# A change to a kernel

A Trainium2 kernel in raw Bass. Each change is traced through the code before it is run; then its result is given, and at the end why.

## The inputs

From the reference program:

~~~python
kernel_name = 'mk_gps_d1_gnn_r8_3ffd64'
~~~

The reference program's inputs, by name, type and shape:

~~~text
x: float32 [6250, 256]
src: int32 [106250]
dst: int32 [106250]
edge_weight: float32 [106250]
L0_gnn_weight: float32 [256, 256]
L0_mix_Wqkv: float32 [1536, 256]
L0_mix_Wout: float32 [256, 512]
L0_mix_bout: float32 [256]
L0_ffn_gate_w: float32 [256, 16]
L0_ffn_gate_b: float32 [16]
L0_ffn_w1: float32 [16, 256, 512]
L0_ffn_b1: float32 [16, 512]
L0_ffn_w2: float32 [16, 512, 256]
L0_ffn_b2: float32 [16, 256]
L0_ffn_gamma: float32 [256]
L0_ffn_beta: float32 [256]
~~~

## The kernel

This version passes the check below. Parts that the changes do not touch are left out, as marked.

~~~python
from contextlib import ExitStack
import concourse.bass as bass
from concourse import mybir
F32 = mybir.dt.float32
I32 = mybir.dt.int32
U32 = mybir.dt.uint32
ALU = mybir.AluOpType
ACT = mybir.ActivationFunctionType
AX = mybir.AxisListType
P = 128
N = 6250
D = 256
KD = D // P
CH = 7
NC = 7
NT = NC * CH
NP = NT * P
PADDED = NP - N
HEADS, DH = 8, 64
INNER = HEADS * DH
NJ = INNER // P
EPS = 1e-5
EDGES = 106250
GT = 4
BG = 2 * CH
BT = BG * GT
NB = -(-EDGES // (BT * P))
NG = NB * BG
ET = NB * BT
HG = CH
HB = BT // 2
RING = 14
W = 128
GW = 448
NW = NP // GW
E, F = 16, 512
FC = F // P
TS = 256
CA = 3
NA = CA * CH * P
B0 = NC
ROUNDS = NC - CA - 1
STARTS = [(B0, CA)] + [(B0 + 3 + 2 * i, CA + 1 + i) for i in range(ROUNDS)]
def expert_tiles(rows, multiple):
    return -(-((rows + E * (TS - 1)) // TS) // multiple) * multiple
SA = expert_tiles(2 * NA, 6)
PER = 6
LATE = SA - PER * ROUNDS
SB = expert_tiles(2 * (N - NA), 2)
NS = SA + SB
XROWS = [SA * TS, SB * TS + TS]
ZR = [-(-n // (NC * P)) for n in XROWS]
assert HB % RING == 0 and NB == B0 + 2 + 2 * ROUNDS
W1ROW = KD * F + FC
W2ROW = FC * D
W2BROW = W2ROW + D
LEAD = BG
def gps_layer(nc, x, src, dst, first_dst, edge_w, gnn_w, wkv, wq, wout, bout, gate_w, gate_b,
              w1b, w2b, gamma, beta, out):
    table = nc.dram_tensor("normed_rows", (NP, D), F32, kind="Internal").ap()
    xs = [nc.dram_tensor(f"rows_by_slot{i}", (NC * ZR[i] * P, D), F32, kind="Internal").ap() for i in range(2)]
    ys = [nc.dram_tensor(f"results_by_slot{i}", (XROWS[i], D), F32, kind="Internal").ap() for i in range(2)]
    with ExitStack() as ctx:
        def sb(name, shape, dt=F32):
            return ctx.enter_context(nc.sbuf_tensor(name, shape, dt))
        def sem(name):
            return ctx.enter_context(nc.semaphore(name))
        def sems(name, n):
            return [sem(f"{name}{i}") for i in range(n)]
# ... lines 70 to 72 left out
        S = sb("S", [P, RING, W])
        gnn_sb = sb("gnn_sb", [P, KD, D])
        M = sb("M", [P, KD, D])
        R = E * max(CA, NC - CA) * CH
        room = sb("room", [P, max(KD * 2 * INNER + 3 * NJ * D + NJ * P + 3 * 2 * INNER,
                                  2 * (W1ROW + W2BROW + FC * TS + 2 * D + KD * TS) + R)])
        def carve(space):
            at = [0]
            def take(*shape):
                n = 1
                for k in shape:
                    n *= k
                at[0] += n
                assert at[0] <= space.shape[1]
                piece = space[:, at[0] - n:at[0]]
                return piece if len(shape) == 1 else piece.rearrange("p (a b) -> p a b", a=shape[0])
            return take
# ... lines 90 to 137 left out
        cy = sb("cy", [P, D])
        etab = sb("etab", [1, NS], I32)
        taken = sb("taken", [1, NS], I32)
        small = sb("small", [P, 160])
        flag = sb("flag", [1, 1], I32)
# ... lines 143 to 158 left out
        ps = ctx.enter_context(nc.psum_tensor("ps", [P, 8, 512], F32))
# ... lines 160 to 192 left out
        t1_done = sem("t1_done")
        t1_copied = sem("t1_copied")
        m_done = sem("m_done")
        m_copied = sem("m_copied")
        x_again = sems("x_again", CH)
        x_biased = sem("x_biased")
        bad_found = sem("bad_found")
        bad_counted = sem("bad_counted")
        flag_ready = sem("flag_ready")
        gen_zeroed = sem("gen_zeroed")
        gen_idx_in = sem("gen_idx_in")
        gen_gathered = sems("gen_gathered", GT)
        gen_dst = sem("gen_dst")
        gen_selected = sem("gen_selected")
        gen_done = sem("gen_done")
        gen_added = sem("gen_added")
        agg_final = sem("agg_final")
        agg_staged = sem("agg_staged")
        layers_done = sem("layers_done")
        x2_done = sem("x2_done")
        y_bn = sem("y_bn")
        y_stats = sem("y_stats")
        y_std = sem("y_std")
        y_rstd = sem("y_rstd")
        y_normed = sem("y_normed")
        y_turned = sem("y_turned")
        y_copied = sem("y_copied")
        gate_done = sem("gate_done")
        logit_done = sem("logit_done")
        hot_done = sem("hot_done")
        ranked = sem("ranked")
        exp_in = sem("exp_in")
        exp_done = sem("exp_done")
        slots_done = sem("slots_done")
        zero_out = sem("zero_out")
        sidx_done = sem("sidx_done")
        row_ready = sem("row_ready")
        scattered = sems("scattered", CH)
        w1_in = sems("w1_in", 2)
        w2_in = sems("w2_in", 2)
        xg_in = sems("xg_in", 2)
        xg_turned = sem("xg_turned")
        xg_copied = sem("xg_copied")
        l1_done = sem("l1_done")
        relu_done = sem("relu_done")
        l2_done = sem("l2_done")
        y_done = sem("y_done")
        ys_out = sems("ys_out", 2)
        sidx_staged = sem("sidx_staged")
        a_picked = sem("a_picked")
        a_again = sem("a_again")
        a_stats = sem("a_stats")
        a_std = sem("a_std")
        a_rstd = sem("a_rstd")
        a_normed = sem("a_normed")
        a_summed = sem("a_summed")
        a_done = sem("a_done")
        a_out = sem("a_out")
        picked = sems("picked", CH)
        y_again = sem("y_again")
        summed = sem("summed")
        half_summed = sem("half_summed")
        f_stats = sem("f_stats")
        f_std = sem("f_std")
        f_rstd = sem("f_rstd")
        f_normed = sem("f_normed")
        f_done = sem("f_done")
        f_out = sems("f_out", CH)
        pool_past = sem("pool_past")
        dve_past = sem("dve_past")
        LEADERS = {"tensor": [group_done, gen_done, tile_turned, kv_done, dots_done, layers_done, gate_done,
                              y_turned, xg_turned, l1_done, l2_done],
                   "vector": [group_added, k_scaled, kv_var_done, x2_done, y_copied, logit_done, y_done,
                              gen_added, half_summed, summed],
                   "scalar": [v_copied, kv_squared, turned_copied, xg_copied, relu_done]}
        ahead = {s for group in LEADERS.values() for s in group}
        def wait(eng, s, n):
            eng.wait_ge(s, n + LEAD if s in ahead else n)
        def start_counters(eng, names):
            for s in names:
                eng.sem_inc(s, LEAD)
        def where_taken(eng, j, work, done, n, by=1):
            some = eng.value_load(taken[0:1, bass.ds(j, 1)], min_val=0, max_val=1)
            with eng.If(some > 0):
                work()
            with eng.Else():
                for s in done:
                    if n(s) is not None:
                        wait(eng, s, n(s))
                    eng.sem_inc(s, by)
        def before(j, s, each):
            return lambda _: None if isinstance(j, int) and j < 2 else each * (j - s)
        def prior(j):
            return 1 if j == 0 else 2
        def chunks(eng, first, last, body):
            with eng.Fori(first, last) as c:
                body(c)
        CONSTS = [(wkv_sb, wkv), (wq_sb, wq), (wout_sb, wout),
                  (gnn_sb[:, :, :], gnn_w), (ew[:, :], edge_w),
                  (gate_sb[:, :, :], gate_w), (src_sb[:, :], src), (dstrel[:, :].bitcast(I32), dst),
                  (base_i[:, :], first_dst.to_broadcast([P, NG])),
                  (bout_b[:, :], bout.to_broadcast([P, D])), (gamma_b[:, :], gamma.to_broadcast([P, D])),
                  (beta_b[:, :], beta.to_broadcast([P, D])), (gb_b[:, :], gate_b.to_broadcast([P, E]))]
        N_CONSTS = 16 * len(CONSTS)
        SHARE = [(BG * k // PER, BG * (k + 1) // PER) for k in range(PER)]
        J0 = SA - LATE
        block = ctx.enter_context(nc.Block())
        @block.sync
        def _(sp):
            def load_x(c):
                for j in range(CH):
                    if not isinstance(c, int):
                        sp.wait_ge(x_in[j], 16 * c)
                    q = c * CH + j
                    sp.dma_start(X2[:, bass.ds(q, 1), :].rearrange("p a d -> p (a d)"),
                                 x[bass.ds(q * P, P), :]).then_inc(x_in[j], 16)
            load_x(0)
            for o, i in CONSTS:
                sp.dma_start(o, i).then_inc(consts_in, 16)
            chunks(sp, 1, NC, load_x)
            def store_table(c):
                sp.wait_ge(normed, CH * c + CH)
                sp.dma_start(table[bass.ds(c * (CH * P), CH * P), :].rearrange("(j p) d -> p j d", p=P),
                             X2[:, bass.ds(c * CH, CH), :]).then_inc(table_out, 16)
            chunks(sp, 0, NC, store_table)
            sp.wait_ge(table_out, 16 * NC)
            sp.wait_ge(flag_ready, 1)
            bad = sp.value_load(flag[0:1, 0:1], min_val=0, max_val=P)
            with sp.If(bad > 0):
                with sp.Fori(0, NG) as g:
                    wait(sp, gen_done, g * NW)
                    sp.dma_start(idx_gen[:, :], src[:, bass.ds(g * GT, GT)]).then_inc(gen_idx_in, 16)
            def load_tile(c, j, again):
                q = c * CH + j
                wait(sp, tile_turned, q - CH + 1 + (NT if again else 0))
                sp.dma_start(tile_in[:, j, :], table[bass.ds(q * P, P), :]).then_inc(tile_loaded[j], 16)
                if again:
                    wait(sp, x2_done, q - CH + 1)
                    sp.dma_start(X2[:, bass.ds(q, 1), :].rearrange("p a d -> p (a d)"),
                                 x[bass.ds(q * P, P), :]).then_inc(x_again[j], 16)
            chunks(sp, 0, NC, lambda c: [load_tile(c, j, False) for j in range(CH)])
            chunks(sp, 0, CA, lambda c: [load_tile(c, j, True) for j in range(CH)])
            def load_rows(part, j, s):
                wait(sp, xg_turned, j - 1)
                sp.dma_start(xg[s], xs[part][bass.ds((j - SA * part) * TS, TS), :].rearrange("(h p) d -> p h d", p=P)).then_inc(xg_in[s], 16)
            def load_weights(j, s):
                def load():
                    e = sp.value_load(etab[0:1, bass.ds(j, 1)], min_val=0, max_val=E - 1)
                    wait(sp, relu_done, j - 1)
                    sp.dma_start(w1_sb[s], w1b[bass.ds(e, 1)].rearrange("a p w -> (a p) w")).then_inc(w1_in[s], 16)
                    wait(sp, y_done, j - 1)
                    sp.dma_start(w2_sb[s], w2b[bass.ds(e, 1)].rearrange("a p w -> (a p) w")).then_inc(w2_in[s], 16)
                where_taken(sp, j, load, (w1_in[s], w2_in[s]), before(j, s, 8), 16)
            def load_tiles(part, i, last=False, store=False):
                for s in range(2):
                    j = 2 * i + s
                    if not (last and s):
                        load_rows(part, j + 1, 1 - s)
                    load_weights(j, s)
                if store:
                    store_a(i - SA // 2 - 1)
            def store_a(q):
                sp.wait_ge(a_done, q + 1)
                sp.dma_start(out[bass.ds(q * P, P), :], cy[:]).then_inc(a_out, 16)
            sp.wait_ge(slots_done, 1)
            for j in range(CH):
                sp.wait_ge(scattered[j], 32 * CA)
            def load_round(i):
                for k in range(PER // 2):
                    load_tiles(0, i * (PER // 2) + k)
                for j in range(CH):
                    load_tile(CA + i, j, True)
            load_rows(0, 0, 0)
            chunks(sp, 0, ROUNDS, load_round)
            for j in range(CH):
                load_tile(NC - 1, j, True)
            chunks(sp, J0 // 2, SA // 2 - 1, lambda i: load_tiles(0, i))
            load_tiles(0, SA // 2 - 1, last=True)
            sp.wait_ge(slots_done, 2)
            for j in range(CH):
                sp.wait_ge(scattered[j], 32 * NC)
            load_rows(1, SA, 0)
            load_tiles(1, SA // 2)
            chunks(sp, SA // 2 + 1, SA // 2 + 1 + CA * CH, lambda i: load_tiles(1, i, store=True))
            for i in range(SA // 2 + 1 + CA * CH, NS // 2):
                load_tiles(1, i, last=(i == NS // 2 - 1))
            sp.wait_ge(a_out, 16 * CA * CH)
            def store_out(c):
                for j in range(CH):
                    q = c * CH + j
                    sp.wait_ge(f_done, q + 1 - CA * CH)
                    sp.dma_start(out[bass.ds(q * P, P), :], tile_in[:, j, :]).then_inc(f_out[j], 16)
            chunks(sp, CA, NC, store_out)
            for j in range(CH):
                sp.wait_ge(f_out[j], 16 * (NC - CA))
        @block.gpsimd
        def _(pool):
            pool.memset(ones[:], 1.0).then_inc(pool_consts, 1)
            pool.memset(eps_t[:], EPS).then_inc(pool_consts, 1)
            pool.memset(aggT[:, :, :], 0.0).then_inc(pool_consts, 1)
            pool.memset(bd, 0.0).then_inc(pool_consts, 1)
            pool.memset(zeros[:], 0.0).then_inc(pool_consts, 1)
            pool.iota(iota[:], [[1, GW]], base=0, channel_multiplier=0, allow_small_or_imprecise_dtypes=True).then_inc(pool_consts, 1)
            pool.wait_ge(pool_consts, 1)
            pool.affine_select(out=ident[:], in_=ones[:], compare_op=ALU.is_equal, fill=0.0, base=0,
                               pattern=[[-1, P]], channel_multiplier=1).then_inc(pool_consts, 1)
            pool.affine_select(out=upper[:], in_=ones[:], compare_op=ALU.is_gt, fill=0.0, base=0,
                               pattern=[[1, P]], channel_multiplier=-1).then_inc(pool_consts, 1)
            pool.iota(small[:, 128:129], [[0, 1]], base=0, channel_multiplier=1,
                      allow_small_or_imprecise_dtypes=True).then_inc(pool_consts, 1)
            pool.wait_ge(table_out, 16 * NC)
            pool.wait_ge(flag_ready, 1)
            bad = pool.value_load(flag[0:1, 0:1], min_val=0, max_val=P)
            with pool.If(bad > 0):
                with pool.Fori(0, NG) as g:
                    pool.wait_ge(gen_idx_in, 16 * (g + 1))
                    pool.sem_inc(pool_past)
                    for t in range(GT):
                        pool.indirect_dma_start(
                            out=ring[:, t, :], out_offset=None, in_=table,
                            in_offset=bass.IndirectOffsetOnAxis(ap=idx_gen[:, t:t + 1], axis=0),
                        ).then_inc(gen_gathered[t], 16)
                wait(pool, gen_done, NG * NW)
            def stage_idx(b, half):
                pool.tensor_copy(idx[:, half, :], src_sb[:, bass.ds(b * BT + half * HB, HB)]).then_inc(idx_staged, 1)
            pool.wait_ge(consts_in, N_CONSTS)
            stage_idx(0, 0)
            def gather_block(b, last=False):
                for m in range(BT):
                    half = m // HB
                    carries = False
                    if m % HB == 0:
                        pool.wait_ge(idx_staged, 2 * b + half + 1)
                        carries = True
                    if (m - RING) // GT != (m - 1 - RING) // GT:
                        wait(pool, group_done, b * BG + (m - RING) // GT + 1)
                        carries = True
                    if carries:
                        pool.sem_inc(pool_past)
                    if m % HB == RING and not (last and half):
                        stage_idx(b + half, 1 - half)
                    pool.indirect_dma_start(
                        out=ring[:, m % RING, :], out_offset=None, in_=table,
                        in_offset=bass.IndirectOffsetOnAxis(ap=idx[:, half, m % HB:m % HB + 1], axis=0),
                    ).then_inc(gathered[m % RING], 16)
            def scatter(part, c):
                if isinstance(c, int):
                    pool.wait_ge(slots_done, 1 if c == 0 else 2)
                if not (isinstance(c, int) and c == 0):
                    for j in range(CH):
                        pool.wait_ge(scattered[j], 32 * c)
                pool.sem_inc(pool_past)
                pool.tensor_copy(sidx[:, :, :], slot_i[:, :, bass.ds(c * CH, CH)]).then_inc(sidx_staged, 1)
                for j in range(CH):
                    if j == 0:
                        pool.wait_ge(sidx_staged, c + 1)
                    pool.wait_ge(row_ready, c * CH + j + 1)
                    pool.sem_inc(pool_past)
                    for k in range(2):
                        pool.indirect_dma_start(
                            out=xs[part], out_offset=bass.IndirectOffsetOnAxis(ap=sidx[:, k, j:j + 1], axis=0),
                            in_=ring[:, j, :], in_offset=None).then_inc(scattered[j], 16)
            chunks(pool, 0, B0 + 2, gather_block)
            pool.wait_ge(zero_out, 16 * (2 * NC + 1))
            scatter(0, 0)
            chunks(pool, 1, CA, lambda c: scatter(0, c))
            for j in range(CH):
                pool.wait_ge(scattered[j], 32 * CA)
            chunks(pool, B0 + 2, NB - 1, gather_block)
            gather_block(NB - 1, last=True)
            scatter(1, CA)
            chunks(pool, CA + 1, NC, lambda c: scatter(1, c))
            for s in range(2):
                pool.wait_ge(ys_out[s], 16 * (SA // 2))
            for j in range(CH):
                pool.wait_ge(scattered[j], 32 * NC)
            def pick_a(q):
                if not isinstance(q, int):
                    pool.wait_ge(a_picked, 32 * q)
                    pool.sem_inc(pool_past)
                pool.tensor_copy(sidx[:, :, 0:1], slot_i[:, :, bass.ds(q, 1)]).then_inc(sidx_staged, 1)
                pool.wait_ge(sidx_staged, NC + q + 1)
                wait(pool, a_summed, q)
                pool.sem_inc(pool_past)
                for k in range(2):
                    pool.indirect_dma_start(
                        out=ring[:, k, :], out_offset=None, in_=ys[0],
                        in_offset=bass.IndirectOffsetOnAxis(ap=sidx[:, k, 0:1], axis=0),
                    ).then_inc(a_picked, 16)
            pick_a(0)
            chunks(pool, 1, CA * CH, pick_a)
            pool.wait_ge(a_picked, 32 * CA * CH)
            pool.wait_ge(a_summed, CA * CH)
            for s in range(2):
                pool.wait_ge(ys_out[s], 16 * (NS // 2))
            def pick(c):
                if not isinstance(c, int):
                    for j in range(CH):
                        pool.wait_ge(picked[j], 32 * (c - CA))
                    pool.sem_inc(pool_past)
                pool.tensor_copy(sidx[:, :, :], slot_i[:, :, bass.ds(c * CH, CH)]).then_inc(sidx_staged, 1)
                for j in range(CH):
                    if j == 0:
                        pool.wait_ge(sidx_staged, NC + CA * CH + c - CA + 1)
                    wait(pool, summed, (c - CA) * CH + j - CH + 1)
                    pool.sem_inc(pool_past)
                    for k in range(2):
                        pool.indirect_dma_start(
                            out=ring[:, 2 * j + k, :], out_offset=None, in_=ys[1],
                            in_offset=bass.IndirectOffsetOnAxis(ap=sidx[:, k, j:j + 1], axis=0),
                        ).then_inc(picked[j], 16)
            pick(CA)
            chunks(pool, CA + 1, NC, pick)
        @block.scalar
        def _(act):
            start_counters(act, LEADERS["scalar"])
            act.wait_ge(pool_consts, 9)
            def norm_chunk(c):
                act.wait_ge(stats_done, c + 1)
                act.activation(rstd[:, bass.ds(c * CH, CH)], mv[:, bass.ds(c * CH, CH), 1], ACT.Sqrt,
                               bias=eps_t[:]).then_inc(std_done, 1)
                act.wait_ge(rstd_done, c + 1)
                for j in range(CH):
                    q = c * CH + j
                    act.activation(X2[:, bass.ds(q, 1), :], X2[:, bass.ds(q, 1), :], ACT.Identity,
                                   bias=nmr[:, bass.ds(q, 1)], scale=rstd[:, bass.ds(q, 1)]).then_inc(normed, 1)
            chunks(act, 0, NC, norm_chunk)
            def copy_turned(n, j):
                wait(act, tile_turned, n + 1)
                act.copy(tT[:, j % 2, :], tps).then_inc(turned_copied, 1)
            def kv_root(q, j):
                wait(act, kv_var_done, q + 1)
                act.activation(kv_var[:, j % 2, :], kv_var[:, j % 2, :], ACT.Sqrt, bias=eps_t[:],
                               scale=1.0 / DH).then_inc(kv_std_done, 1)
            def zero_slots(b):
                for rows, zr in zip(xs, ZR):
                    act.dma_start(rows[bass.ds(b * (zr * P), zr * P), :].rearrange("(p a) d -> p a d", p=P),
                                  zeros[:].unsqueeze(1).to_broadcast([P, zr, D])).then_inc(zero_out, 16)
            act.dma_start(ys[1][SB * TS:, :].rearrange("(p a) d -> p a d", p=P),
                          zeros[:].unsqueeze(1).to_broadcast([P, TS // P, D])).then_inc(zero_out, 16)
            def kv_tile(b, j, first):
                q = b * CH + j
                if j == 2:
                    zero_slots(b)
                wait(act, kv_done, q - prior(j) + 1)
                copy_turned(q, j)
                if not (first and j == 0):
                    kv_root(q - 1, (j - 1) % CH)
                wait(act, kv_done, q + 1)
# ... lines 542 to 545 left out
            for j in range(CH):
                kv_tile(0, j, True)
            chunks(act, 1, NC, lambda b: [kv_tile(b, j, False) for j in range(CH)])
            kv_root(NT - 1, CH - 1)
            act.wait_ge(t1_done, 1)
# ... lines 551 to 553 left out
            def layers(c1, c2):
                def normed_row(j):
                    q = c2 * CH + j
                    wait(act, y_turned, q - prior(j) + 1)
                    act.activation(yt[:, j % 2, :], X2[:, bass.ds(q, 1), :], ACT.Identity,
                                   bias=nmr[:, bass.ds(q, 1)], scale=rstd[:, bass.ds(q, 1)]).then_inc(y_normed, 1)
# ... lines 560 to 562 left out
                for j in range(CH):
                    if c1 is not None:
# ... lines 565 to 568 left out
                        copy_turned(NT + q, j)
                    if c2 is not None and j + 1 < CH:
                        normed_row(j + 1)
                if c1 is not None:
# ... lines 573 to 575 left out
            def row(out_ap, q):
                return act.activation(out_ap, X2[:, bass.ds(q, 1), :], ACT.Identity,
                                      bias=nmr[:, bass.ds(q, 1)], scale=rstd[:, bass.ds(q, 1)])
            def exp_part(part, c0, c1):
                act.wait_ge(exp_in, part + 1)
                p1 = prob[:, 1, c0 * CH:c1 * CH]
                act.activation(p1, p1, ACT.Exp).then_inc(exp_done, 1)
            def row_for_scatter(c, j):
                if not isinstance(c, int) or c > 0:
                    act.wait_ge(scattered[j], 32 * c)
                row(ring[:, j, :], c * CH + j).then_inc(row_ready, 1)
            def rows_chunk(c):
                for j in range(CH):
                    if isinstance(c, int):
                        wait(act, group_done, BG * (B0 + 2 if c == 0 else NB))
                    row_for_scatter(c, j)
            def xg_copy(j, s):
                wait(act, xg_turned, j + 1)
                act.copy(xgT[s], xgps.rearrange("p (k t) -> p k t", k=KD)).then_inc(xg_copied, 1)
            def store_y(j, s, part=1):
                wait(act, y_done, j + 1)
                act.dma_start(ys[part][bass.ds((j - SA * part) * TS, TS), :].rearrange("(h p) d -> p h d", p=P), yo[s]).then_inc(ys_out[s], 16)
            def moe_tile(j, s, first=False, last=False, part=1):
                def relu():
                    wait(act, l1_done, j + 1)
                    wait(act, l2_done, j - 1)
                    for f in range(FC):
                        r = act.activation(hT[s][:, f, :], wide[s][:, f * TS:(f + 1) * TS], ACT.Relu,
                                           bias=w1_sb[s][:, KD * F + f:KD * F + f + 1])
                    r.then_inc(relu_done, 1)
                if not last:
                    xg_copy(j + 1, 1 - s)
                where_taken(act, j, relu, (relu_done,), lambda _: j)
                if not first:
                    store_y(j - 1, 1 - s, part)
            layers(0, None)
            chunks(act, 1, CA, lambda c: layers(c, c - 1))
            layers(None, CA - 1)
            exp_part(0, 0, CA)
            rows_chunk(0)
            chunks(act, 1, CA, rows_chunk)
            def one_round(i, c2):
                xg_copy(PER * i, 0)
                for k in range(PER):
                    moe_tile(PER * i + k, k % 2, first=(k == 0), last=(k == PER - 1), part=0)
                store_y(PER * i + PER - 1, 1, part=0)
                layers(CA + i, c2)
            act.wait_ge(slots_done, 1)
            one_round(0, None)
            chunks(act, 1, ROUNDS, lambda i: one_round(i, CA + i - 1))
            layers(NC - 1, NC - 2)
            layers(None, NC - 1)
            xg_copy(J0, 0)
            exp_part(1, CA, NC)
            rows_chunk(CA)
            for j in range(J0, SA):
                moe_tile(j, j % 2, first=(j == J0), last=(j == SA - 1), part=0)
                n = 7 * (j - J0 - 5) // 2
                for i in range(max(n, 0), max(n + 4 - (j - J0) % 2, 0)):
                    if i < CH * (NC - CA - 1):
                        row_for_scatter(CA + 1 + i // CH, i % CH)
            store_y(SA - 1, 1, part=0)
            act.wait_ge(slots_done, 2)
            xg_copy(SA, 0)
            def again_a(q):
                row(ay[:], q).then_inc(a_again, 1)
            def finish_a(q):
                act.wait_ge(a_stats, q + 1)
                act.activation(small[:, 48:49], mvc[:, 0, 1:2], ACT.Sqrt, bias=eps_t[:]).then_inc(a_std, 1)
                if not isinstance(q, int):
                    act.wait_ge(a_out, 16 * q)
                act.wait_ge(a_rstd, q + 1)
                act.activation(cy[:], ay[:], ACT.Identity, bias=small[:, 50:51], scale=small[:, 49:50]).then_inc(a_normed, 1)
            def moe_a(i, first=False):
                q = i - SA // 2
                moe_tile(2 * i, 0, first=first)
                again_a(q)
                moe_tile(2 * i + 1, 1)
                finish_a(q)
            moe_a(SA // 2, first=True)
            chunks(act, SA // 2 + 1, SA // 2 + CA * CH, moe_a)
            for j in range(SA + 2 * CA * CH, NS):
                moe_tile(j, j % 2, last=(j == NS - 1))
            store_y(NS - 1, 1)
            def out_chunk(c):
                for j in range(CH):
# ... lines 662 to 675 left out
        def _(dve):
# ... lines 677 to 733 left out
            dve.wait_ge(flag_ready, 1)
            bad = dve.value_load(flag[0:1, 0:1], min_val=0, max_val=P)
            with dve.If(bad > 0):
                dve.wait_ge(table_out, 16 * NC)
# ... lines 738 to 756 left out
            def select(h, g):
                wait(dve, group_done, h * HG + g - 2)
                for t in range(GT):
                    m = g * GT + t
                    ins = dve.tensor_scalar(S[:, m % RING, :], iota[:, 0:W], dstrel[:, bass.ds(h * HB + m, 1)],
                                            ew[:, bass.ds(h * HB + m, 1)], ALU.is_equal, ALU.mult)
                ins.then_inc(selected, 1)
            def add_group(h, g, n):
                G = h * HG + g
                start = dve.value_load(base_i[0:1, bass.ds(G, 1)], min_val=0, max_val=NP - W)
                wait(dve, group_done, G + 1)
                wait(dve, group_added, G)
                win = aggT[:, :, bass.ds(start, W)]
                dve.tensor_tensor(win, win, aggps[g % n % 2].rearrange("p (k n) -> p k n", k=KD),
                                  ALU.add).then_inc(group_added, 1)
            def kv_stats(q, j):
                wait(dve, kv_squared, q + 1)
                dve.tensor_reduce(kv_var[:, j % 2, :], sq.rearrange("p (h d) -> p h d", d=DH), AX.X,
                                  ALU.add).then_inc(kv_var_done, 1)
            def kv_recip(q, j):
                dve.wait_ge(kv_std_done, q + 1)
                dve.reciprocal(kv_r[:, :], kv_var[:, j % 2, :]).then_inc(kv_r_done, 1)
                dve.wait_ge(kv_r_done, 2 * q + 1)
                dve.tensor_tensor(kv_s[:, j % 2, :], kv_r[:, 0:HEADS], kv_r[:, HEADS:], ALU.mult).then_inc(kv_r_done, 1)
                dve.wait_ge(kv_r_done, 2 * q + 2)
                wait(dve, dots_done, q - prior(j) + 1)
                dve.tensor_tensor(ks[:, j % 2, :].rearrange("p (h d) -> p h d", d=DH),
                                  wide[j % 2][:, 0:INNER].rearrange("p (h d) -> p h d", d=DH),
                                  kv_s[:, j % 2, :].unsqueeze(2).to_broadcast([P, HEADS, DH]),
                                  ALU.mult).then_inc(k_scaled, 1)
            def kv_step(b, j, first):
                q = b * CH + j
                head = first and j == 0
                if not head:
                    add_group(2 * b, 2 * j - 1, BG)
                select(2 * b, 2 * j + 1)
                if not head:
                    kv_stats(q - 1, (j - 1) % CH)
                add_group(2 * b, 2 * j, BG)
                select(2 * b, 2 * j + 2)
                if not head:
                    kv_recip(q - 1, (j - 1) % CH)
            select(0, 0)
            for j in range(CH):
                kv_step(0, j, True)
            chunks(dve, 1, NC, lambda b: [kv_step(b, j, False) for j in range(CH)])
            kv_stats(NT - 1, CH - 1)
            kv_recip(NT - 1, CH - 1)
# ... lines 805 to 808 left out
            add_group(2 * B0, -1, BG)
            def layers(c1, c2, h=None, n=HG, selected_first=False):
                def group(g):
                    if g + 1 < n:
                        select(h, g + 1)
                    add_group(h, g, n)
                def logit(j):
                    wait(dve, gate_done, c2 * CH + j + 1)
                    dve.tensor_tensor(logits[:, j, :], wide[j % 2][:, 512:512 + E], gb_b[:], ALU.add).then_inc(logit_done, 1)
                if h is not None and not selected_first:
                    select(h, 0)
                for j in range(CH + 2):
                    if c1 is not None and j < CH:
                        dve.wait_ge(x_again[j], 16 * (c1 + 1))
                        row = X2[:, bass.ds(c1 * CH + j, 1), :].rearrange("p a d -> p (a d)")
                        dve.tensor_tensor(row, row, bout_b[:], ALU.add).then_inc(x_biased, 1)
                    if h is not None and j < CH:
                        for g in range(j * n // CH, (j + 1) * n // CH):
                            group(g)
                    if c2 is not None and j < CH:
                        wait(dve, y_turned, c2 * CH + j + 1)
                        wait(dve, gate_done, c2 * CH + j - prior(j) + 1)
                        dve.tensor_copy(yT[:, j % 2, :], yps).then_inc(y_copied, 1)
                    if c1 is not None:
# ... lines 833 to 838 left out
                        if j >= 2:
                            wait(dve, x2_done, q - 1)
                            dve.sem_inc(dve_past)
                            dve.bn_stats(bn[:, j - 2, :], X2[:, bass.ds(q - 2, 1), :].rearrange("p a d -> p (a d)"))
                    if c2 is not None and 1 <= j <= CH:
                        logit(j - 1)
                dve.drain()
# ... lines 846 to 861 left out
                if c1 is not None:
# ... lines 863 to 866 left out
                    dve.scalar_tensor_tensor(out=nmr[:, cols], in0=mv[:, cols, 0], scalar=-1.0, in1=rstd[:, cols],
                                             op0=ALU.mult, op1=ALU.mult).then_inc(y_rstd, 1)
            def route(part, c0, c1, tile0, n_tiles, bank, beside):
                nt = (c1 - c0) * CH
                cols = slice(c0 * CH, c1 * CH)
# ... lines 872 to 890 left out
                dve.tensor_tensor(hs, h1, h2, ALU.add).then_inc(hot_done, 1)
                dve.wait_ge(ranked, part + 1)
                dve.tensor_copy(tot[:, 0:E * nt], ps[:, bank + 1, 0:E * nt])
                dve.drain()
# ... lines 895 to 953 left out
                dve.drain()
                dve.tensor_scalar(etab[:, tile0:tile0 + n_tiles], row, float(E - 1), None, ALU.min)
                dve.tensor_scalar(taken[:, tile0:tile0 + n_tiles], row, float(E), None, ALU.is_lt)
                beside(6)
                dve.wait_ge(exp_done, part + 1)
                dve.tensor_scalar(prob[:, 0, cols], prob[:, 1, cols], 1.0, None, ALU.add)
                dve.drain()
# ... lines 961 to 964 left out
            def moe_y(j, s):
                wait(dve, l2_done, j + 1)
                dve.wait_ge(w2_in[s], 8 * (j + 2 - s))
                if not (isinstance(j, int) and j < 2):
                    dve.wait_ge(ys_out[s], 8 * (j - s))
                dve.tensor_tensor(yo[s], outps.rearrange("p (h d) -> p h d", h=2),
                                  w2_sb[s][:, W2ROW:].unsqueeze(1).to_broadcast([P, 2, D]), ALU.add).then_inc(y_done, 1)
            layers(0, None, 2 * B0, selected_first=True)
            chunks(dve, 1, CA, lambda c: layers(c, c - 1, 2 * B0 + c))
            layers(None, CA - 1)
            def edges_beside(g):
                select(2 * B0 + CA, g)
                if g:
                    add_group(2 * B0 + CA, g - 1, HG)
            route(0, 0, CA, 0, SA, 4, edges_beside)
            add_group(2 * B0 + CA, HG - 1, HG)
            def one_round(i, c2):
                h = 2 * B0 + CA + 1 + 4 * i
                for k in range(PER):
                    for g in range(*SHARE[k]):
                        select(h, g)
                        if g:
                            add_group(h, g - 1, BG)
                    if k:
                        moe_y(PER * i + k - 1, (k - 1) % 2)
                add_group(h, BG - 1, BG)
                moe_y(PER * i + PER - 1, 1)
                layers(CA + i, c2, h + 2, BG)
            one_round(0, None)
            chunks(dve, 1, ROUNDS, lambda i: one_round(i, CA + i - 1))
            layers(NC - 1, NC - 2)
            layers(None, NC - 1)
            LATE_Y = {1: J0, 4: J0 + 1, 6: J0 + 2}
            def experts_beside(n):
                if n in LATE_Y:
                    moe_y(LATE_Y[n], LATE_Y[n] % 2)
            route(1, CA, NC, SA, SB, 0, experts_beside)
            for j in range(J0 + len(LATE_Y), SA):
                moe_y(j, j % 2)
            def finish_a(q, part):
                row = X2[:, bass.ds(q, 1), :].rearrange("p a d -> p (a d)")
                if part == 0:
                    dve.wait_ge(a_picked, 32 * (q + 1))
                    dve.wait_ge(a_again, q + 1)
# ... lines 1009 to 1018 left out
                else:
# ... lines 1020 to 1027 left out
                    dve.tensor_tensor(cy[:], cy[:], row, ALU.add).then_inc(a_done, 1)
            def moe_a(i, first=False):
                q = i - SA // 2
                if not first:
                    moe_y(2 * i - 1, 1)
                finish_a(q, 0)
                moe_y(2 * i, 0)
                finish_a(q, 1)
            moe_a(SA // 2, first=True)
            chunks(dve, SA // 2 + 1, SA // 2 + CA * CH, moe_a)
            for j in range(SA + 2 * CA * CH - 1, NS):
                moe_y(j, j % 2)
            def out_chunk(c):
                def weigh(j, k):
                    q = c * CH + j
                    if k == 0:
                        dve.wait_ge(picked[j], 32 * (c - CA + 1))
                        dve.wait_ge(y_again, q + 1 - CA * CH)
                    else:
                        wait(dve, half_summed, q + 1 - CA * CH)
                    dve.scalar_tensor_tensor(out=tile_in[:, j, :], in0=ring[:, 2 * j + k, :],
                                             scalar=prob[:, k, bass.ds(q, 1)], in1=tile_in[:, j, :],
                                             op0=ALU.mult, op1=ALU.add).then_inc((half_summed, summed)[k], 1)
# ... lines 1051 to 1081 left out
        def _(pe):
            start_counters(pe, LEADERS["tensor"])
            def edge_group(h, g):
                G = h * HG + g
                pe.wait_ge(selected, G + 1)
                wait(pe, group_added, G if g == 0 else G - 1)
                for t in range(GT):
                    m = g * GT + t
                    pe.wait_ge(gathered[m % RING], 16 * (h * (HB // RING) + m // RING + 1))
                    for f in range(KD):
                        mm = pe.matmul(aggps[g % 2][:, f * W:(f + 1) * W], ring[:, m % RING, f * P:(f + 1) * P],
                                       S[:, m % RING, :], start=(t == 0 and f == 0), stop=(t == GT - 1),
                                       skip_group_check=True)
                mm.then_inc(group_done, 1)
            def turn(n, c, j, passes):
                pe.wait_ge(tile_loaded[j], 16 * (c + 1 + passes * NC))
                wait(pe, turned_copied, n)
                for k in range(KD):
                    mm = pe.transpose(tps[:, k * P:(k + 1) * P], tile_in[:, j, k * P:(k + 1) * P], ident[:])
                mm.then_inc(tile_turned, 1)
            def kv_mm(q, j):
                wait(pe, turned_copied, q + 1)
                wait(pe, k_scaled, q - prior(j) + 1)
                wait(pe, v_copied, q - prior(j) + 1)
                for h in range(2):
                    for k in range(KD):
                        mm = pe.matmul(wide[j % 2][:, h * 512:(h + 1) * 512], tT[:, j % 2, k * P:(k + 1) * P],
                                       wkv_sb[:, k, h * 512:(h + 1) * 512], start=(k == 0), stop=(k == KD - 1))
                mm.then_inc(kv_done, 1)
            def dots(q, j, first):
                wait(pe, k_scaled, q + 1)
                wait(pe, v_copied, q + 1)
                for a in range(NJ):
                    mm = pe.matmul(dotps[:, a, :], vs[:, j % 2, a * P:(a + 1) * P], ks[:, j % 2, a * P:(a + 1) * P],
                                   start=(first and a == 0), stop=False, skip_group_check=True)
                mm.then_inc(dots_done, 1)
            def kv_step(b, j, first):
                q = b * CH + j
                edge_group(2 * b, 2 * j)
                turn(q, b, j, 0)
                edge_group(2 * b, 2 * j + 1)
                kv_mm(q, j)
                if not (first and j == 0):
                    dots(q - 1, (j - 1) % CH, first and j == 1)
            pe.wait_ge(pool_consts, 9)
            pe.wait_ge(bad_found, 1)
            pe.matmul(ps[:, 3, 0:1], ones[:], small[:, 4:5], start=True, stop=True).then_inc(bad_counted, 1)
            pe.wait_ge(dve_consts, 1)
            pe.wait_ge(flag_ready, 1)
            bad = pe.value_load(flag[0:1, 0:1], min_val=0, max_val=P)
            with pe.If(bad > 0):
                with pe.Fori(0, NG) as g:
                    with pe.Fori(0, NW) as v:
# ... lines 1135 to 1138 left out
                        for t in range(GT):
                            for f in range(KD):
                                mm = pe.matmul(ps[:, 4 + f, 0:GW], ring[:, t, f * P:(f + 1) * P], Sgen[:, t, :],
                                               start=(t == 0), stop=(t == GT - 1), skip_group_check=True)
                        mm.then_inc(gen_done, 1)
                wait(pe, gen_added, NG * NW)
            for j in range(CH):
                kv_step(0, j, True)
            chunks(pe, 1, NC, lambda b: [kv_step(b, j, False) for j in range(CH)])
            dots(NT - 1, CH - 1, False)
            pe.wait_ge(bd_done, 2)
            for a in range(NJ):
                mm = pe.matmul(wide[0][:, a * D:(a + 1) * D], bd[:, a, :], wout_sb[:, a, :], start=True, stop=True)
            mm.then_inc(t1_done, 1)
            pe.wait_ge(t1_copied, 1)
# ... lines 1154 to 1159 left out
            def layers(c1, c2, h=None, n=HG):
                def mix_gnn(j):
                    q = c1 * CH + j
                    wait(pe, turned_copied, NT + q + 1)
                    pe.wait_ge(agg_staged, q + 1)
                    wait(pe, x2_done, q - prior(j) + 1)
                    for m, (lhs, rhs) in enumerate(((tT, M), (aT, gnn_sb))):
                        for k in range(KD):
                            mm = pe.matmul(wide[j % 2][:, 0:D], lhs[:, j % 2, k * P:(k + 1) * P], rhs[:, k, :],
                                           start=(m == 0 and k == 0), stop=(m == 1 and k == KD - 1))
                    mm.then_inc(layers_done, 1)
                def gate(j):
                    q = c2 * CH + j
                    wait(pe, y_copied, q + 1)
                    wait(pe, logit_done, q - prior(j) + 1)
                    for k in range(KD):
                        mm = pe.matmul(wide[j % 2][:, 512:512 + 96], yT[:, j % 2, k * P:(k + 1) * P], gate_sb[:, k, :],
                                       start=(k == 0), stop=(k == KD - 1))
                    mm.then_inc(gate_done, 1)
                for j in range(CH + 1):
# ... lines 1180 to 1192 left out
                    if j:
                        if c1 is not None:
                            mix_gnn(j - 1)
                        if c2 is not None:
                            gate(j - 1)
            def rank(part, nt, bank):
                pe.wait_ge(hot_done, part + 1)
                pe.matmul(ps[:, bank, 0:E * nt], upper[:], Hs[:, 0:E * nt], start=True, stop=True)
                pe.matmul(ps[:, bank + 1, 0:E * nt], ones[:], Hs[:, 0:E * nt], start=True, stop=True).then_inc(ranked, 1)
            def xg_turn(j, s):
                pe.wait_ge(xg_in[s], 8 * (j + 2 - s))
                wait(pe, xg_copied, j)
                for h in range(2):
                    for k in range(KD):
                        mm = pe.transpose(xgps[:, k * TS + h * P:k * TS + (h + 1) * P],
                                          xg[s][:, h, k * P:(k + 1) * P], ident[:])
                mm.then_inc(xg_turned, 1)
            def layer1(j, s):
                def products():
                    wait(pe, xg_copied, j + 1)
                    wait(pe, relu_done, j - 1)
                    pe.wait_ge(w1_in[s], 8 * (j + 2 - s))
                    for f in range(FC):
                        for k in range(KD):
                            mm = pe.matmul(wide[s][:, f * TS:(f + 1) * TS],
                                           w1_sb[s][:, k * F + f * P:k * F + (f + 1) * P], xgT[s][:, k, :],
                                           start=(k == 0), stop=(k == KD - 1))
                    mm.then_inc(l1_done, 1)
                where_taken(pe, j, products, (l1_done,), lambda _: j)
            def layer2(j, s):
                def products():
                    wait(pe, relu_done, j + 1)
                    wait(pe, y_done, j)
                    pe.wait_ge(w2_in[s], 8 * (j + 2 - s))
                    for h in range(2):
                        for f in range(FC):
                            mm = pe.matmul(outps[:, h * D:(h + 1) * D], hT[s][:, f, h * P:(h + 1) * P],
                                           w2_sb[s][:, f * D:(f + 1) * D], start=(f == 0), stop=(f == FC - 1))
                    mm.then_inc(l2_done, 1)
                where_taken(pe, j, products, (l2_done,), lambda _: j)
            def moe_tile(j, s, first=False, last=False, edges=()):
                layer1(j, s)
                for h, g in edges:
                    edge_group(h, g)
                if not last:
                    xg_turn(j + 1, 1 - s)
                if not first:
                    layer2(j - 1, 1 - s)
            layers(0, None, 2 * B0)
            chunks(pe, 1, CA, lambda c: layers(c, c - 1, 2 * B0 + c))
            layers(None, CA - 1)
            rank(0, CA * CH, 4)
# ... lines 1245 to 1247 left out
            def one_round(i, c2):
                h = 2 * B0 + CA + 1 + 4 * i
                if c2 is not None:
                    free_banks(CA + i, CA + i - 1)
                xg_turn(PER * i, 0)
                for k in range(PER):
                    moe_tile(PER * i + k, k % 2, first=(k == 0), last=(k == PER - 1),
                             edges=[(h, g) for g in range(*SHARE[k])])
                layer2(PER * i + PER - 1, 1)
                wait(pe, y_done, PER * (i + 1))
                layers(CA + i, c2, h + 2, BG)
            def free_banks(c1, c2):
                wait(pe, x2_done, c1 * CH)
                wait(pe, y_copied, c2 * CH)
                wait(pe, logit_done, c2 * CH)
            one_round(0, None)
            chunks(pe, 1, ROUNDS, lambda i: one_round(i, CA + i - 1))
            layers(NC - 1, NC - 2)
            layers(None, NC - 1)
            free_banks(NC, NC)
            xg_turn(J0, 0)
            moe_tile(J0, 0, first=True)
            rank(1, (NC - CA) * CH, 0)
            for j in range(J0 + 1, SA):
                moe_tile(j, j % 2, last=(j == SA - 1))
            layer2(SA - 1, 1)
            pe.wait_ge(slots_done, 2)
            xg_turn(SA, 0)
            moe_tile(SA, 0, first=True)
            moe_tile(SA + 1, 1)
            chunks(pe, SA // 2 + 1, NS // 2 - 1, lambda i: [moe_tile(2 * i + s, s) for s in range(2)])
            moe_tile(NS - 2, 0)
            moe_tile(NS - 1, 1, last=True)
            layer2(NS - 1, 1)
def kernel(x, src, dst, edge_weight, L0_gnn_weight, L0_mix_Wqkv, L0_mix_Wout, L0_mix_bout,
           L0_ffn_gate_w, L0_ffn_gate_b, L0_ffn_w1, L0_ffn_b1, L0_ffn_w2, L0_ffn_b2, L0_ffn_gamma,
# ... lines 1284 to 1287 left out
    def pad(a, n, value):
        a = np.asarray(a)
        return np.concatenate([a, np.full((n - len(a),) + a.shape[1:], value, a.dtype)])
    def by_partition(w):
        w = np.asarray(w)
        return np.ascontiguousarray(w.reshape(-1, P, w.shape[1]).transpose(1, 0, 2))
# ... lines 1294 to 1314 left out
    }
    nc = bacc.Bacc("TRN2", target_bir_lowering=False, num_devices=1)
    feed, args = {}, {}
    for name, a in arrays.items():
        a = np.ascontiguousarray(a)
        feed[f"in_{name}"] = a
        args[name] = nc.dram_tensor(f"in_{name}", a.shape, mybir.dt.from_np(a.dtype), kind="ExternalInput").ap()
    args["out"] = nc.dram_tensor("result", (NP, D), F32, kind="ExternalOutput").ap()
# ... lines 1323 to 1326 left out
~~~

## The check

Each version is built for the chip and then run in the instruction-level simulator with its race detector on. The run must end, and the outputs must be finite and agree with the reference within bounds. A version can fail by a data race, a semaphore race, a deadlock, NaN or inf, wrong values, a read of memory that it has not written, or a refusal by the build. The simulator fills memory that was never written with NaN and refuses most reads of bytes that still belong to an earlier tile. The race detector takes semaphore waits and drains, with what follows from them, as order. Queue order serves between TensorE's matmuls and transposes, except in the row-tile case below; on another engine it does not order a compute instruction's write after an earlier compute instruction's read, whatever the distance. It also counts as data races, when nothing orders them, two engines on one PSUM bank and 32-partition quadrant, reads included; two matmuls from different row tiles of one tiling mode into one bank and quadrant; and two Pool instructions in which different Q7 cores both read or both write the same 16 partitions, the cores being counted from each operand's start partition. A wait on an engine's compute instruction covers its earlier compute instructions. Most reads of SBUF or PSUM bytes last written under another tensor's name are refused, padding included.

## Change 1, to the kernel above

~~~diff
--- before.py
+++ after.py
@@ -335,20 +335,28 @@
             def load_rows(part, j, s):
                 wait(sp, xg_turned, j - 1)
                 sp.dma_start(xg[s], xs[part][bass.ds((j - SA * part) * TS, TS), :].rearrange("(h p) d -> p h d", p=P)).then_inc(xg_in[s], 16)
-            def load_weights(j, s):
+            def load_w1(j, s):
                 def load():
                     e = sp.value_load(etab[0:1, bass.ds(j, 1)], min_val=0, max_val=E - 1)
                     wait(sp, relu_done, j - 1)
                     sp.dma_start(w1_sb[s], w1b[bass.ds(e, 1)].rearrange("a p w -> (a p) w")).then_inc(w1_in[s], 16)
+                where_taken(sp, j, load, (w1_in[s],), before(j, s, 8), 16)
+            def load_w2(j, s):
+                def load():
+                    e = sp.value_load(etab[0:1, bass.ds(j, 1)], min_val=0, max_val=E - 1)
                     wait(sp, y_done, j - 1)
                     sp.dma_start(w2_sb[s], w2b[bass.ds(e, 1)].rearrange("a p w -> (a p) w")).then_inc(w2_in[s], 16)
-                where_taken(sp, j, load, (w1_in[s], w2_in[s]), before(j, s, 8), 16)
-            def load_tiles(part, i, last=False, store=False):
+                where_taken(sp, j, load, (w2_in[s],), before(j, s, 8), 16)
+            def load_tiles(part, i, first=False, flush=False, last=False, store=False):
                 for s in range(2):
                     j = 2 * i + s
                     if not (last and s):
                         load_rows(part, j + 1, 1 - s)
-                    load_weights(j, s)
+                    load_w1(j, s)
+                    if not (first and s == 0):
+                        load_w2(j - 1, 1 - s)
+                if flush or last:
+                    load_w2(2 * i + 1, 1)
                 if store:
                     store_a(i - SA // 2 - 1)
             def store_a(q):
@@ -359,23 +367,24 @@
                 sp.wait_ge(scattered[j], 32 * CA)
             def load_round(i):
                 for k in range(PER // 2):
-                    load_tiles(0, i * (PER // 2) + k)
+                    load_tiles(0, i * (PER // 2) + k, first=(k == 0), flush=(k == PER // 2 - 1))
                 for j in range(CH):
                     load_tile(CA + i, j, True)
             load_rows(0, 0, 0)
             chunks(sp, 0, ROUNDS, load_round)
             for j in range(CH):
                 load_tile(NC - 1, j, True)
-            chunks(sp, J0 // 2, SA // 2 - 1, lambda i: load_tiles(0, i))
+            load_tiles(0, J0 // 2, first=True)
+            chunks(sp, J0 // 2 + 1, SA // 2 - 1, lambda i: load_tiles(0, i))
             load_tiles(0, SA // 2 - 1, last=True)
             sp.wait_ge(slots_done, 2)
             for j in range(CH):
                 sp.wait_ge(scattered[j], 32 * NC)
             load_rows(1, SA, 0)
-            load_tiles(1, SA // 2)
-            chunks(sp, SA // 2 + 1, SA // 2 + 1 + CA * CH, lambda i: load_tiles(1, i, store=True))
-            for i in range(SA // 2 + 1 + CA * CH, NS // 2):
-                load_tiles(1, i, last=(i == NS // 2 - 1))
+            load_tiles(1, SA // 2, first=True)
+            chunks(sp, SA // 2 + 1, SA // 2 + CA * CH, lambda i: load_tiles(1, i, store=True))
+            for i in range(SA // 2 + CA * CH, NS // 2):
+                load_tiles(1, i, last=(i == NS // 2 - 1), store=(i == SA // 2 + CA * CH))
             sp.wait_ge(a_out, 16 * CA * CH)
             def store_out(c):
                 for j in range(CH):
~~~

### Trace

1. Hunks in order. (a) `load_weights` splits into `load_w1` (w1_sb[s], w1_in[s], waits relu_done) and `load_w2` (w2_sb[s], w2_in[s], waits y_done); each has its own `value_load` of etab and its own `where_taken`. (b) `load_tiles` gains `first` and `flush`: trip j issues rows j+1, w1(j), w2(j-1), with w2(2i+1) at a flush or last. (c) `load_round` passes first at k=0 and flush at k=2. (d) Tiles 18 and 19 leave the Fori. (e) Part 1: first=True at i=SA//2, a Fori one trip shorter, and a Python tail with last and store.

2. Constants. NA=2688. SA: (5376+4080)//256=36, already a multiple of 6. ROUNDS=3, LATE=18, J0=18. SB: (7124+4080)//256=43, rounded to 44. NS=80, SA//2=18, CA*CH=21, NS//2=40.

3. Is each w2 tile loaded exactly once, in order? Round i, k=0: s=0 skips; s=1 gives 6i. k=1 gives 6i+1, 6i+2. k=2 gives 6i+3, 6i+4, and the flush `load_w2(2 * i + 1, 1)` has its i equal to 3i+2, hence 6i+5. Rounds 0 to 2 cover 0..17. Then i=9 with first gives 18. The Fori 10..16 gives 19..32. i=17 gives 33, 34, and last gives 35. Part 1: i=18 gives 36; the Fori 19..38 gives 37..76; i=39 gives 77, 78, then 79. All 80 appear once, none twice. The w1 loads are 0..79 as well.

4. Parity and increments: `load_w2(j - 1, 1 - s)` uses tile 2i-1 with slot 1 and tile 2i with slot 0. The else arm waits `each * (j - s)`: tile 1 needs 0, tile 4 needs 32, tile 79 needs 624. Two earlier slot-0 increments of 16 precede tile 4, and 39 slot-1 increments precede tile 79 (624). PE waits `8 * (j + 2 - s)`: 16 for tile 0, 640 for tile 79. These counts agree.

5. Can two increments of w2_in[s] be in flight together? In the taken arm, `wait(sp, y_done, j - 1)` requires moe_y(j-2), and that waited `dve.wait_ge(w2_in[s], 8 * (j + 2 - s))` for tile j-2. The previous load has fully landed before the next is issued. The else arm waits for the full previous count itself. The same holds for w1: relu_done at j-1 follows layer1(j-2), which waited w1_in when taken; an untaken j-2 was incremented by the sync engine itself after its own wait. The Trainium skill's DMA page warns about two DMAs in flight sharing one semaphore; that situation does not arise.

6. Does the w2 write race with readers of the slot now that its arm has no relu_done wait? The readers of w2_sb[s] are the PE's layer2(j-2) and the vector read of `w2_sb[s][:, W2ROW:]` in moe_y(j-2). The latter waits l2_done at j-1 and increments y_done, so y_done at j-1 covers both. The activation engine reads only w1_sb. The removed relu wait protected w1_sb and stays in load_w1. The first w2 load also remains after slots_done and scattered, so what room held earlier is released by the same waits as before.

7. Does delaying w2 close a cycle? First trips on sync: rows0; rows1, w1(0); rows2 (tile 0 turned), w1(1), w2(0); rows3 (tile 1 turned), w1(2) (relu 0), w2(1); rows4 (tile 2 turned), w1(3) (relu 1), w2(2) (y 0). PE: turn0, layer1(0), turn1, layer1(1), turn2, layer2(0), layer1(2), turn3, layer2(1). Everything layer2(0) needs is issued before any sync wait that depends on it.

8. Middle trip j: rows(j+1) needs turn(j-1), which follows layer2(j-4) on PE. w1(j) needs relu(j-2), which needs l2 of j-4. w2(j-1) needs y(j-3), hence w2(j-3). All those w2 tiles were issued in earlier trips, the latest issued being j-2. No wait reaches a load that is still behind it.

9. Round end: flush w2(6i+5) waits for y(6i+3). PE does layer2(6i+3) in moe_tile k=4, and DVE's moe_y for it comes at k=4, before any need of tile 6i+5. The load_tile calls follow, as before; the layers code that consumes them runs on PE after y_done reaches 6(i+1), for which the flush has supplied the weights. Without the flush there would be trouble, but it is there.

10. The part-1 route: PE runs layer1(18), turn19, rank. Sync needs turn18, relu 17 and y 16 to issue w1(19) and w2(18), and turn19, relu 18 and y 17 for w2(19). The body of route is partly left out, but nothing seen there waits on sync ahead of these. Its etab and taken writes cover columns 36..79; w2(35) reads column 35.

11. store_a: at trip i it stores q=i-19, needing moe_y(2i-2) and act's finish_a of the same q. moe_y(2i-2) needs w2(2i-2), issued at trip i-1. Act's moe_tile(2i-1) needs rows 2i and w1(2i-1), also issued then. Act's `a_out` wait at 16*q needs store q-1, one trip back. In trip i, w2(2i) waits for y(2i-2), which DVE does before finish_a(q,1). Parts of DVE's finish_a are not printed; the printed waits close.

12. Tail i=39: w2(79) waits for y(77) before store_a(20). DVE reaches moe_y(77) after finish_a(20,1); act's finish_a(20) needs a_out 320, i.e. stores 0..19, made by the Fori 19..38. So y(77) does not need store 20. Stores are q=0..20, and `16 * CA * CH` is met. Formerly range(40, 40) was empty and the Fori's last trip loaded rows 80; that load is now dropped. xg_turn's last wait is tile 79, 8*(79+2-1)=640 on xg_in[1]; rows 80 was an extra xg_in[0] increment nobody waits for.

13. Indices and build: inside Fori the smallest j-1 is 0, since the k=0, s=0 case is skipped in Python, so ds never goes negative. The added value_load reads etab, written by route before slots_done. Register use is one short-lived value in each arm. No new operand or memory appears.

14. Weighing: the riskiest access is the later w2 DMA over slot s, closed by `wait(sp, y_done, j - 1)`; the riskiest order is the round's last tile, closed by the flush. No fault was found, so a pass is forecast.

Verdict before the run: it passes the check (chance of passing: 93 in 100).

### Result

The version passed the check.

## Why change 1 passed

A near version deadlocked:

~~~text
DeadlockException: Deadlock detected!
simulate(): machine quiescent with 6 timeline(s) still parked — deadlock:
  The program has branches, so an instruction said to be still to come may never run.
  Core 0: DVE is stuck at I-11760 (EventSemaphore, just before kernel.py:979): w2_in1 (Sem207) is 624 and must be >= 640. SP I-757 (EventSemaphore, just after kernel.py:348) would have added 16, but SP has gone past it and it hasn't run.
  Core 0: PE is stuck at I-17216 (EventSemaphore): barrier_Pool_Activation_PE_DVE_SP_release (Sem97) is 0 and must be >= 1. PL I-17223 (EventSemaphore) would add 4, but comes 93 instructions after I-3253, where PL is stuck.
[cut]
~~~

From that version to this one:

~~~diff
--- before.py
+++ after.py
@@ -383,7 +383,7 @@
             load_rows(1, SA, 0)
             load_tiles(1, SA // 2, first=True)
-            chunks(sp, SA // 2 + 1, SA // 2 + 1 + CA * CH, lambda i: load_tiles(1, i, store=True))
-            for i in range(SA // 2 + 1 + CA * CH, NS // 2):
-                load_tiles(1, i, last=(i == NS // 2 - 1))
+            chunks(sp, SA // 2 + 1, SA // 2 + CA * CH, lambda i: load_tiles(1, i, store=True))
+            for i in range(SA // 2 + CA * CH, NS // 2):
+                load_tiles(1, i, last=(i == NS // 2 - 1), store=(i == SA // 2 + CA * CH))
             sp.wait_ge(a_out, 16 * CA * CH)
             def store_out(c):
~~~

Delaying each w2 load by one tile leaves the last tile's weights without a following trip to load them, so every run of tiles must end with a flush. `load_tiles` issues `load_w2(2 * i + 1, 1)` only when `flush or last` holds. The rounds pass `flush=(k == PER // 2 - 1)`, and part 0 ends with an explicit `last=True`.

For part 1, SA is 36, NS is 80 and CA*CH is 21. The dynamic loop now covers i = 19..38. The Python tail is `range(39, 40)`, and its one trip has `last=(i == NS // 2 - 1)` true, so w2(79) is issued.

In the near version the dynamic loop ran 19..39 and the tail was `range(40, 40)`, which is empty. `last` was never true and w2(79) was never handled. Slot 1 received the tiles 1, 3, ..., 77, which is 39 increments of 16, or 624. `dve.wait_ge(w2_in[s], 8 * (j + 2 - s))` at tile 79 asks for 640. The message shows exactly these values, with SP already past its increment.

PE stood at the final barrier, so it had most likely taken the untaken arm of `layer2(79)`. The sync engine's increment is owed for an untaken tile too. This rule comes from the code. The original `load_weights` loaded w1 and w2 of a tile in the same trip, so the empty tail did no harm there.

On a chip. No chip run of this version is shown, and a pass in the simulator leaves that open.

The trace in hindsight. The forecast was right. Steps 3 and 12 decided it: all 80 w2 tiles are counted once, and the trip i = 39 issues w2(79) without needing store 20. Step 14 ranked the round's flush as the riskiest order. The near run failed at the tail flush instead, which steps 3 and 12 had covered.

Step 13 is false in a detail: "one short-lived value in each arm". Each helper loads `some` before the branch and `e` in the taken arm, and the Else arm loads none.

The result settles the doubts that steps 10 and 11 left open, since parts of `route` and the vector engine's `finish_a` are not printed, as far as the simulator goes.

To carry over. When a load is delayed by one loop trip, list the tiles it handles through every dynamic loop and Python tail, and check that a tail range carrying the final flush is not empty. Compare the last consumer's semaphore target with the increments issued, untaken tiles included.
